# A change to a kernel

A Trainium2 kernel in Tile. Each change is traced through the code before it is run; then its result is given, and at the end why.

## The inputs

The reference program's inputs, by name, type and shape:

~~~text
x: float32 [8, 512, 512]
ctx_2048: float32 [8, 64, 512]
mask_BxS2_ik0: int32 [8, 64]
g_xattn: float32 [1]
g_ffn: float32 [1]
L0_xattn_Wq: float32 [512, 512]
L0_xattn_bq: float32 [512]
L0_xattn_Wk: float32 [512, 512]
L0_xattn_bk: float32 [512]
L0_xattn_Wv: float32 [512, 512]
L0_xattn_bv: float32 [512]
L0_xattn_Wo: float32 [512, 512]
L0_xattn_bo: float32 [512]
L0_xattn_ln_gamma: float32 [512]
L0_xattn_ln_beta: float32 [512]
L0_xattn_residual_scale: float32 []
L0_ffn_gate_w: float32 [2048, 512]
L0_ffn_gate_b: float32 [2048]
L0_ffn_val_w: float32 [2048, 512]
L0_ffn_val_b: float32 [2048]
L0_ffn_out_w: float32 [512, 2048]
L0_ffn_out_b: float32 [512]
~~~

## The kernel

This version passes the check below. Parts that the changes do not touch are left out, as marked.

~~~python
import math
from contextlib import ExitStack
import concourse.bass as bass
import concourse.tile as tile
from concourse import mybir
from concourse.masks import make_identity
from concourse._compat import with_exitstack
F32 = mybir.dt.float32
BF16 = mybir.dt.bfloat16
I32 = mybir.dt.int32
U8 = mybir.dt.uint8
AF = mybir.ActivationFunctionType
ALU = mybir.AluOpType
AX = mybir.AxisListType
P = 128
# ... lines 16 to 22 left out
def common_path(
# ... lines 24 to 42 left out
    gate_w: bass.AP,
    val_w: bass.AP,
    gv_rows: bass.AP,
    out_w: bass.AP,
    out_b: bass.AP,
    out: bass.AP,
):
    nc = tc.nc
    NT, D = x.shape
    T, B = mask.shape
    S = NT // B
    F = gate_w.shape[1]
    NH = 16
    HD = D // NH
    DC = D // P
    FC = F // P
    ST = S // P
    CT = B * T // P
    NW = 512
    ROWS = 32
    rsqrt_hd = 1.0 / max(math.sqrt(HD), 1e-8)
    assert D == NW and HD == 32 and T == 64 and DC == 4 and ST == 4 and F == 4 * NW
# ... lines 65 to 77 left out
    const = ctx.enter_context(tc.tile_pool(name="const", bufs=1))
    xpool = ctx.enter_context(tc.tile_pool(name="xpool", bufs=1))
    work = ctx.enter_context(tc.tile_pool(name="work", bufs=1))
    psum = ctx.enter_context(tc.tile_pool(name="psum", bufs=4, space=bass.MemoryType.PSUM))
    psum4 = ctx.enter_context(tc.tile_pool(name="psum4", bufs=4, space=bass.MemoryType.PSUM))
    dram = ctx.enter_context(tc.tile_pool(name="dram", bufs=2, space=bass.MemoryType.DRAM))
# ... lines 84 to 105 left out
    for c in range(DC):
        nc.sync.dma_start(out=cT_in[c], in_=cxT[c * P : (c + 1) * P, :])
        nc.sync.dma_start(out=wk_sb[c], in_=wk[c * P : (c + 1) * P, :])
    bk_sb = const.tile([P, DC], F32, name="bk_sb")
    nc.sync.dma_start(out=bk_sb, in_=bk)
    xt = {}
# ... lines 112 to 118 stand in the diff
    for hh in range(2):
        nc.sync.dma_start(out=mask_i[hh * T : (hh + 1) * T, :], in_=mask)
    scal = const.tile([P, 3], F32, name="scal")
    for i, v in enumerate((g_xattn, g_ffn, rs_in)):
        bcast(v, scal[:, i : i + 1])
    nc.sync.dma_start(out=wv_sb, in_=wv.rearrange("(c p) o -> p c o", p=P))
# ... lines 125 to 131 left out
    bet_bc = const.tile([P, D], F32, name="bet_bc")
    bcast(ln_beta, bet_bc)
    bo_bc = const.tile([P, D], F32, name="bo_bc")
    ob_bc = const.tile([P, D], F32, name="ob_bc")
# ... lines 136 to 138 left out
    most = const.tile([P, B], F32, name="most")
    def constants():
        nc.vector.tensor_copy(attend_f, mask_i)
        nc.vector.tensor_scalar(attend_f, attend_f, 0.5, None, ALU.is_gt)
        nc.vector.tensor_scalar(esc, attend_f, rsqrt_hd, None, ALU.mult)
        nc.vector.tensor_scalar(esh, attend_f, 50.0, -50.0, ALU.mult, ALU.add)
# ... lines 145 to 150 stand in the diff
        ps = bank()
        nc.tensor.matmul(ps[:, 0:B], ones, attend_f, start=True, stop=True)
        nc.vector.tensor_scalar(most, ps[:, 0:B], 0.5, 1e21, ALU.is_lt, ALU.mult)
        nc.vector.tensor_scalar(most, most, 1e9, None, ALU.add)
    tg = const.tile([P, 2], F32, name="tg")
    rs = const.tile([P, 2], F32, name="rs")
# ... lines 157 to 159 left out
    def rsqrt(dst, var, n=1):
        nc.vector.tensor_scalar(dst, var, EPS, None, ALU.add)
        nc.gpsimd.tensor_tensor(dst, dst, mhalf[:, :n], ALU.pow)
    st_ = {}
    def ln1_stats(b, *ts):
        if b >= B:
            return
        if 0 in ts:
            mv = work.tile([P, ST, 2], F32, tag="ln1_mv", name="ln1_mv", bufs=2)
            rstd = work.tile([P, ST], F32, tag="ln1_r", name="ln1_r", bufs=2)
            st_[b, "ln1"] = mv, rstd
        mv, rstd = st_[b, "ln1"]
        for t in ts:
            st = work.tile([P, 6], F32, tag="ln1_st", name="ln1_st", bufs=2)
            nc.vector.bn_stats(st, xt[b * ST + t])
# ... lines 175 to 180 stand in the diff
        mv, rstd = st_[b, "ln1"]
        for t in ts:
            src = xt[b * ST + t]
            hs = work.tile([P, D], F32, tag="hs", name="hs", bufs=2)
# ... lines 185 to 192 stand in the diff
        if 0 in ts:
            st_[b, "hT"] = work.tile([P, DC, S], F32, tag="hT", name="hT")
        for t in ts:
            hs = st_[b, "hs", t]
            ps = bank()
            for c in range(DC):
                nc.tensor.transpose(ps[:, c * P : (c + 1) * P], hs[:, c * P : (c + 1) * P], ident)
            nc.scalar.copy(
                st_[b, "hT"][:, :, t * P : (t + 1) * P], ps.rearrange("p (c t) -> p c t", c=DC)
            )
    def queries(b, o):
        if b >= B:
            return
        hT = st_[b, "hT"]
        ps = bank()
        for c in range(DC):
            nc.tensor.matmul(
                ps, wq_sb[:, c, o * P : (o + 1) * P], hT[:, c, :],
                start=(c == 0), stop=(c == DC - 1),
            )
        qT = work.tile([P, S], F32, tag="qT", name="qT", bufs=DC)
        nc.scalar.activation(qT, ps, AF.Identity, bias=bq_sb[:, o : o + 1])
        st_[b, "qT", o] = qT
    def pair_up(b):
        src = vtok[(b % 2) * T : (b % 2 + 1) * T, b // 2, :].rearrange(
            "p (a e j r d) -> p e r a j d", e=2, j=2, r=2, d=HD
        )
        for q in range(2):
            dst = vx[b % 2][q * T : (q + 1) * T].rearrange("p (a e) j d -> p e a j d", e=2)
            for e in range(2):
                nc.gpsimd.tensor_copy(dst[:, e], src[:, e, q ^ e])
    def scores(b, a, pool, tag, prpool=work, prtag="prob"):
        banks = [pool.tile([P, NW], F32, tag=tag, name=tag) for _ in range(4)]
        for e in range(2):
            o = 2 * a + e
            for r, ps in enumerate(banks):
                rows = slice(r * HD, (r + 1) * HD)
                q = r % 2 ^ e
                nc.tensor.matmul(
                    ps[q * T : (q + 1) * T, :],
                    kT[rows, o, b * T : (b + 1) * T], st_[b, "qT", o][rows, :],
                    start=True, stop=True,
                )
        prs = []
        for ps in banks:
            pr = prpool.tile([P, S], F32, tag=prtag, name=prtag, bufs=4)
            nc.scalar.activation(
                pr, ps, AF.Exp, scale=esc[:, b : b + 1], bias=esh[:, b : b + 1]
            )
            prs.append(pr)
        st_[b, "pr", a] = prs
    def sums(b, a):
        banks = bank(), bank()
        for q, ps in enumerate(banks):
            for r, pr in enumerate(st_[b, "pr", a]):
                rows = slice(q * T, (q + 1) * T)
                nc.tensor.matmul(
                    ps[r * HD : (r + 1) * HD, :], ones[rows, :HD], pr[rows, :],
                    start=True, stop=True,
                )
        den = work.tile([P, 2, S], F32, tag="den", name="den", bufs=1)
        for q, ps in enumerate(banks):
            nc.scalar.copy(den[:, q, :], ps)
        rows = dram.tile([4, 2 * S], F32, tag="rows", name="rows")
        nc.sync.dma_start(out=rows, in_=den[0:P:HD].rearrange("r q n -> r (q n)"))
        dense = work.tile([P, S // 16], F32, tag="dense", name="dense", bufs=2)
        nc.sync.dma_start(out=dense, in_=rows.rearrange("r (c n) -> (r c) n", n=S // 16))
        st_[b, "dense", a] = dense
    def spread(b, a):
        if a == 0:
            st_[b, "rden"] = work.tile([P, 2, S // 16], F32, tag="rden", name="rden", bufs=2)
        rden = st_[b, "rden"][:, a, :]
        nc.vector.reciprocal(rden, st_[b, "dense", a])
        over = dram.tile([4, 2, S], F32, tag="over", name="over")
        nc.sync.dma_start(
            out=over.rearrange("r q s -> r (q s)").rearrange("r (c n) -> (r c) n", n=S // 16),
            in_=rden,
        )
        R = work.tile([P, 2, S], F32, tag="R", name="R", bufs=1)
        for r in range(4):
            nc.sync.dma_start(
                out=R[r * HD : (r + 1) * HD], in_=over[r].partition_broadcast(HD)
            )
        st_[b, "R", a] = R
    def values(b, a):
        prs, R = st_[b, "pr", a], st_[b, "R", a]
        banks = bank(), bank()
        for e in range(2):
            for r in range(4):
                q = r % 2 ^ e
                rows = slice(q * T, (q + 1) * T)
                nc.tensor.matmul(
                    banks[q][r * HD : (r + 1) * HD, :],
                    vx[b % 2][rows, 2 * a + e, r // 2, :], prs[r][rows, :],
                    start=True, stop=True,
                )
        for q, ps in enumerate(banks):
            cT = work.tile([P, S], F32, tag="cT", name="cT", bufs=DC)
            nc.vector.tensor_tensor(cT, ps, R[:, q, :], ALU.mult)
            st_[b, "cT", 2 * a + q] = cT
    def check_sums(b):
        r = st_[b, "rden"].rearrange("p a n -> p (a n)")
        ok = work.tile([P, 2 * S // 16], F32, tag="ok", name="ok", bufs=1)
        nc.vector.tensor_scalar(ok, r, most[:, b : b + 1], None, ALU.is_le)
        nc.vector.scalar_tensor_tensor(
            ok, r, 2e-22, ok, ALU.is_ge, ALU.mult, accum_out=nok[:, b : b + 1]
        )
    def project_out(b, t):
        mv = mvall[:, b * ST + t, :]
        ps = bank()
        for c in range(DC):
            nc.tensor.matmul(
                ps, st_[b, "cT", c][:, t * P : (t + 1) * P], wo_sb[:, c, :],
                start=(c == 0), stop=(c == DC - 1),
            )
        if t == 0:
            st_[b, "d"] = work.tile([P, ST, D], F32, tag="d", name="d")
        d = st_[b, "d"][:, t, :]
        nc.vector.tensor_tensor(d, ps, bo_bc, ALU.add)
        st = work.tile([P, 6], F32, tag="lnd_st", name="lnd_st", bufs=2)
        nc.vector.bn_stats(st, d)
        nc.vector.bn_aggr(mv, st)
        nc.vector.scalar_tensor_tensor(d, d, mv[:, 0:1], gam_bc, ALU.subtract, ALU.mult)
    def add_delta(b):
        a = work.tile([P, ST], F32, tag="lnd_a", name="lnd_a", bufs=2)
        nc.vector.tensor_scalar(
            a, mvall[:, b * ST : (b + 1) * ST, 1], rs[:, 1:2], None, ALU.mult
        )
        rsqrt(a, a, ST)
        nc.vector.tensor_scalar(a, a, rs[:, 0:1], None, ALU.mult)
        for t in range(ST):
            xs = xt[b * ST + t]
            nc.vector.scalar_tensor_tensor(
                xs, st_[b, "d"][:, t, :], a[:, t : t + 1], xs, ALU.mult, ALU.add
            )
    def verdict():
# ... lines 329 to 331 left out
        nc.vector.tensor_reduce(chk[:, 0:1], ok, AX.X, ALU.min)
        for i, t in enumerate((mvall.rearrange("p t s -> p (t s)"), ksum)):
            fin = work.tile([P, t.shape[1]], F32, tag=f"fin{i}", name=f"fin{i}")
            nc.vector.tensor_scalar(fin, t, 0.0, 0.0, ALU.mult, ALU.is_equal)
            nc.vector.tensor_reduce(chk[:, i + 1 : i + 2], fin, AX.X, ALU.min)
        nc.vector.tensor_reduce(chk[:, 3:4], chk[:, 0:3], AX.X, ALU.add)
# ... lines 338 to 341 left out
        nc.tensor.matmul(ps[:, 0:1], ones, st_["chk"][:, 3:4], start=True, stop=True)
        nc.vector.tensor_copy(bad, ps[:, 0:1])
    FP8 = mybir.dt.float8e4
    weights = {}
    gw = const.tile([P, 3], F32, name="gw")
# ... lines 347 to 367 stand in the diff
        )
    def mean(i, name):
        _, half, acc = st_[name]
        tot = stage.tile([P, 1], F32, tag="tot", name="tot", bufs=2)
        nc.vector.tensor_reduce(tot, acc, AX.X, ALU.add)
        ps = bank()
        nc.tensor.matmul(ps[:, 0:1], ones, tot, start=True, stop=True)
        g = gw[:, i : i + 1]
        nc.vector.tensor_scalar(g, ps[:, 0:1], 1.0 / (F * D), 1e-5, ALU.mult, ALU.max)
        nc.vector.tensor_scalar(half[:, 0:1], g, 0.5, None, ALU.mult)
        nc.vector.tensor_scalar(half[:, 1:2], g, -0.5, None, ALU.mult)
        nc.vector.reciprocal(half[:, 2:3], g)
    def ternary(name, q, rounded):
        part, half, _ = st_[name]
        flat = weights[name].rearrange("p c n -> p (c n)").rearrange("p (q m) -> p q m", q=DC)
        if rounded:
            w = part[q]
            nc.scalar.activation(w, w, AF.Identity, scale=half[:, 2:3], bias=magic)
            nc.scalar.activation(flat[:, q, :], w, AF.Sign, bias=nmagic, saturate=False)
            return
        neg = stage.tile([P, F], BF16, tag="wneg", name="wneg")
        nc.vector.tensor_scalar(neg, part[q], half[:, 1:2], None, ALU.is_lt)
        nc.vector.scalar_tensor_tensor(
            flat[:, q, :], part[q], half[:, 0:1], neg, ALU.is_gt, ALU.subtract, saturate=False
        )
    brow = const.tile([4 * ROWS, 2, NW], BF16, name="brow")
    def bias_load():
# ... lines 395 to 426 stand in the diff
        if step == 0:
            mv = work.tile([P, ST, 2], F32, tag="ln2_mv", name="ln2_mv", bufs=2)
            rstd = work.tile([P, ST], F32, tag="ln2_r", name="ln2_r", bufs=2)
            nm = work.tile([P, ST], F32, tag="ln2_n", name="ln2_n", bufs=2)
            gx = work.tile([P, ST], F32, tag="x_g", name="x_g", bufs=2)
            st_[b, "ln2"] = mv, rstd, nm, gx
        mv, rstd, nm, gx = st_[b, "ln2"]
        if step < 2:
            for i in range(2 * step, 2 * step + 2):
                st = work.tile([P, 6], F32, tag="ln2_st", name="ln2_st", bufs=2)
                nc.vector.bn_stats(st, xt[b * ST + i])
# ... lines 438 to 442 left out
        if step == 2:
            for i in range(ST):
                xs = xt[b * ST + i]
                h2 = fp.tile([P, D], F32, tag="h2", name="h2", bufs=ST + 1)
                nc.scalar.activation(h2, xs, AF.Identity, bias=nm[:, i : i + 1])
                nc.gpsimd.tensor_tensor(xs, xs, ob_bc, ALU.add)
                st_[b, "h2", i] = h2
            return
        if step < 5:
            for i in range(2 * step - 6, 2 * step - 4):
                nc.vector.tensor_reduce(
                    gx[:, i : i + 1], st_[b, "h2", i], AX.X, ALU.max, apply_absolute_value=True
# ... lines 455 to 458 left out
        s = fp.tile([P, ST], F32, tag="x_s", name="x_s", bufs=2)
        nc.vector.reciprocal(s, gx)
        nc.vector.tensor_tensor(rstd, rstd, s, ALU.mult)
        sgv = fp.tile([P, 2, ST], F32, tag="sgv", name="sgv", bufs=2)
        for i in range(2):
            nc.vector.tensor_scalar(sgv[:, i, :], gx, unit[:, i : i + 1], None, ALU.mult)
        ub = fp.tile([P, ST, 3], BF16, tag="ub", name="ub", bufs=2)
        ur = fp.tile([P, ST], F32, tag="ur", name="ur", bufs=2)
        nc.vector.tensor_copy(ub[:, :, 0], s)
        nc.vector.tensor_tensor(ur, s, ub[:, :, 0], ALU.subtract)
        nc.vector.tensor_copy(ub[:, :, 1], ur)
        nc.vector.tensor_tensor(ub[:, :, 2], ur, ub[:, :, 1], ALU.subtract)
        for r in range(4):
            nc.gpsimd.tensor_copy(
                u[:, :, r * ROWS : r * ROWS + 9].rearrange("p g (j i) -> p g j i", i=3),
                ub.unsqueeze(3).to_broadcast([P, ST, 3, 3]),
            )
        uT = fp.tile([P, ST, P], BF16, tag="uT", name="uT", bufs=2)
        nc.sync.dma_start_transpose(out=uT, in_=u.rearrange("p g k -> p (g k)"))
        st_[b, "in"] = rstd, sgv, uT
    def ffn_in(b, i):
        h2, s = st_[b, "h2", i], st_[b, "in"][0]
        nc.scalar.activation(h2, h2, AF.Identity, scale=s[:, i : i + 1], bias=magic)
        xq = fp.tile([P, D], BF16, tag="xq", name="xq", bufs=2)
        nc.vector.tensor_scalar(xq, h2, MAGIC, None, ALU.subtract)
        xqT = fp.tile([P, DC, P], BF16, tag="xqT", name="xqT", bufs=2)
# ... lines 485 to 487 left out
    def ffn_mid(b, i, jj, pool=psum4, tag="four"):
        xqT, sgv, uT = st_[b, "xqT", i], *st_[b, "in"][1:]
        if jj == 0:
            st_[b, "h", i] = fp.tile([P, F], F32, tag="h", name="h", bufs=2)
        h = st_[b, "h", i]
        four = [pool.tile([P, NW], F32, tag=tag, name=tag) for _ in range(4)]
        for r, ps in enumerate(four):
            rows = slice(r * ROWS, (r + 1) * ROWS)
            nc.tensor.matmul(ps, uT[rows, i, :], brow[rows, jj, :], start=True, stop=False)
        for r, ps in enumerate(four):
            cols = slice((2 * jj + r // 2) * NW, (2 * jj + r // 2 + 1) * NW)
            w = weights["val" if r % 2 else "gate"]
# ... lines 500 to 503 left out
        for k in range(2):
            cols = slice((2 * jj + k) * NW, (2 * jj + k + 1) * NW)
            gate = fp.tile([P, NW], F32, tag="gate", name="gate", bufs=3)
            nc.scalar.activation(gate, four[2 * k], AF.Silu, scale=sgv[:, 0, i : i + 1])
            nc.vector.scalar_tensor_tensor(
                h[:, cols], four[2 * k + 1], sgv[:, 1, i : i + 1], gate, ALU.mult, ALU.mult
            )
    def ffn_quant(b, i):
        h = st_[b, "h", i]
        gx = fp.tile([P, 1], F32, tag="h_g", name="h_g", bufs=4)
        nc.vector.tensor_reduce(gx, h, AX.X, ALU.max, apply_absolute_value=True)
        nc.vector.tensor_scalar(gx, gx, 1e-5, 1.0 / QMAX, ALU.max, ALU.mult)
        s = fp.tile([P, 1], F32, tag="h_s", name="h_s", bufs=4)
        nc.vector.reciprocal(s, gx)
        so = fp.tile([P, 1], F32, tag="so", name="so", bufs=4)
# ... lines 519 to 521 left out
    def ffn_quant2(b, i):
        h, s = st_[b, "h", i], st_[b, "h_s", i]
        for half in range(2):
            cols = slice(half * F // 2, (half + 1) * F // 2)
            hq = fp.tile([P, F // 2], BF16, tag="hq", name="hq", bufs=2)
            nc.scalar.activation(h[:, cols], h[:, cols], AF.Identity, scale=s, bias=magic)
            nc.vector.tensor_scalar(hq, h[:, cols], MAGIC, None, ALU.subtract)
            late = b * ST + i - (B - 2) * ST
            pool, tag, bufs = (work, "prob", 4) if late > 0 and late % 3 else (fp, "hqT", 2)
            hqT = pool.tile([P, FC // 2, P], BF16, tag=tag, name="hqT", bufs=bufs)
            nc.sync.dma_start_transpose(out=hqT, in_=hq)
            st_[b, "hqT", i, half] = hqT
    def ffn_out(b, i):
        t = b * ST + i
        ps = bank()
        for c in range(FC):
            hqT = st_[b, "hqT", i, c // (FC // 2)]
            nc.tensor.matmul(
                ps, hqT[:, c % (FC // 2), :], weights["out"][:, c, :],
                start=(c == 0), stop=(c == FC - 1),
            )
        o = fp.tile([P, D], F32, tag="o", name="o", bufs=2)
        nc.vector.scalar_tensor_tensor(o, ps, st_[b, "so", i], xt[t], ALU.mult, ALU.add)
# ... lines 545 to 556 stand in the diff
            nc.tensor.matmul(
# ... lines 558 to 572 stand in the diff
            nc.tensor.matmul(
                ps, cT_in[c][:, t * P : (t + 1) * P], wv_sb[:, c, :],
                start=(c == 0), stop=(c == DC - 1),
            )
        nc.vector.tensor_tensor(vtok[:, t, :], ps, bv_bc, ALU.add)
        magnitude("gate", t)
    for r in range(4):
        src = wo.rearrange("(c g p) n -> g p c n", g=4, p=HD)[r]
        dst = wo_sb[r * HD : (r + 1) * HD]
        if r % 2 == 0:
            nc.sync.dma_start(out=dst, in_=src)
            continue
# ... lines 585 to 594 stand in the diff
        if done[name] < len(tiles):
            part(*tiles[done[name]])
            done[name] += 1
    def tile_in():
        take("in", ffn_in)
    def tile_mid(half, *home):
        ffn_mid(*tiles[done["mid"]], half, *home)
        done["mid"] += half
    def tile_max():
        take("max", ffn_quant)
    def tile_quant():
# ... lines 606 to 705 stand in the diff
        ln1_stats(b + 1, 3)
        add_delta(b - 1)
        tile_quant()
        tile_mid(0)
        tile_in()
        sums(b, 0)
        if b > 2:
            queries(b, 2)
        ln1(b + 1, 0, 1)
        ffn_stats(b - 1, 0)
        if b > 2:
            queries(b, 3)
        ffn_stats(b - 1, 1)
        tile_mid(1)
        spread(b, 0)
        ln1_turn(b + 1, 0, 1)
        ln1(b + 1, 2, 3)
        tile_max()
        tile_out()
        load_x((b + 2) * ST)
        tile_quant()
        values(b, 0)
        ln1_turn(b + 1, 2, 3)
        tile_mid(0)
        ffn_stats(b - 1, 2)
        scores(b, 1, psum, "bank")
        ffn_stats(b - 1, 3)
        tile_in()
        tile_mid(1)
        sums(b, 1)
        ffn_stats(b - 1, 4)
        queries(b + 1, 0)
        tile_max()
        tile_out()
        load_x((b + 2) * ST + 1)
        tile_quant()
        ffn_stats(b - 1, 5)
        tile_mid(0)
        spread(b, 1)
        queries(b + 1, 1)
        tile_in()
        tile_mid(1)
        ln1_stats(b + 2, 0)
        tile_max()
        tile_out()
        load_x((b + 2) * ST + 2)
        tile_quant()
        values(b, 1)
        tile_mid(0)
        ln1_stats(b + 2, 1)
        if b + 1 < B:
            pair_up(b + 1)
        project_out(b, 0)
        tile_in()
        project_out(b, 1)
        tile_out()
        load_x((b + 2) * ST + 3)
        project_out(b, 2)
        check_sums(b)
# ... lines 765 to 772 stand in the diff
    tile_max()
    late(0)
    tile_quant()
    tile_in()
    late(1)
    add_delta(B - 1)
# ... lines 779 to 781 left out
    late(0)
    tile_in()
    ffn_stats(B - 1, 0)
    ffn_stats(B - 1, 1)
    late(1)
    ffn_stats(B - 1, 2)
    tile_max()
    tile_quant()
    ffn_stats(B - 1, 3)
    late(0)
    ffn_stats(B - 1, 4)
    late(1)
    ffn_stats(B - 1, 5)
# ... lines 795 to 799 left out
    for i in range(ST):
        late(0)
        tile_in()
        late(1)
# ... lines 804 to 814 left out
def general_path(
# ... lines 816 to 833 left out
    gate_w: bass.AP,
    gate_b: bass.AP,
    val_w: bass.AP,
    val_b: bass.AP,
    out_w: bass.AP,
    out_b: bass.AP,
    out: bass.AP,
):
    nc = tc.nc
    NT, D = x.shape
    T, B = mask.shape
    S = NT // B
    F = gate_b.shape[0]
    NH = 16
    HD = D // NH
    DC = D // P
    FC = F // P
    ST = S // P
    NTILE = NT // P
    CT = B * T // P
    NW = 512
# ... lines 855 to 857 left out
    const = ctx.enter_context(tc.tile_pool(name="const", bufs=1))
# ... lines 859 to 874 left out
    xt = [
        x_lo.tile([P, D], F32, tag=f"x{i}", name=f"x{i}") for i in range(N_LO * ST)
    ]
    def load_x(b):
        for t in range(b * ST, (b + 1) * ST):
            nc.sync.dma_start(out=xt[t], in_=x[t * P : (t + 1) * P, :])
    def rsqrt(dst, var, n=1):
        nc.vector.tensor_scalar(dst, var, EPS, None, ALU.add)
        nc.gpsimd.tensor_tensor(dst, dst, mhalf[:, :n], ALU.pow)
    def nan_to_num(dst, src, pool):
        neg = pool.tile([P, D], F32, tag="clean_neg", name="clean_neg")
        fin = pool.tile([P, D], U8, tag="clean_fin", name="clean_fin")
        nc.vector.tensor_scalar(dst, src, FLT_MAX, LIM, ALU.is_gt, ALU.mult)
        nc.vector.tensor_scalar(neg, src, -FLT_MAX, -LIM, ALU.is_lt, ALU.mult)
        nc.vector.tensor_tensor(dst, dst, neg, ALU.add)
        nc.vector.tensor_scalar(fin, src, 0.0, 0.0, ALU.mult, ALU.is_equal)
        nc.vector.copy_predicated(dst, fin, src)
    attn = ExitStack()
    apool = attn.enter_context(tc.tile_pool(name="apool", bufs=1))
    work = attn.enter_context(tc.tile_pool(name="work", bufs=1))
# ... lines 895 to 908 left out
    load_x(0)
# ... lines 910 to 929 left out
    bet_bc = apool.tile([P, D], F32, name="bet_bc")
    bcast(ln_beta, bet_bc)
# ... lines 932 to 936 left out
    nc.vector.tensor_scalar(hi, hi, -bound, None, ALU.add)
    tg = const.tile([P, 2], F32, name="tg")
    nc.scalar.activation(tg, scal[:, 0:2], AF.Tanh)
# ... lines 940 to 942 left out
    nc.vector.tensor_scalar(gam_bc, gam_bc, tg[:, 0:1], None, ALU.mult)
    nc.vector.tensor_scalar(bet_bc, bet_bc, tg[:, 0:1], None, ALU.mult)
    def layernorm_stats(src, tag):
        st = work.tile([P, 6], F32, tag=f"{tag}_st", name=f"{tag}_st", bufs=2)
        nc.vector.bn_stats(st, src)
# ... lines 948 to 950 left out
    def ln1(b):
        hT = work.tile([P, DC, S], F32, tag="T8", name="hT")
        for t in range(ST):
            src = xt[b * ST + t]
            mv = layernorm_stats(src, "ln1")
            rstd = work.tile([P, 1], F32, tag="ln1_r", name="ln1_r", bufs=4)
            rsqrt(rstd, mv[:, 1:2])
            hs = work.tile([P, D], F32, tag="hs", name="hs", bufs=2)
            nc.vector.tensor_scalar(hs, src, mv[:, 0:1], rstd, ALU.subtract, ALU.mult)
            nc.gpsimd.tensor_tensor(src, src, bet_bc, ALU.add)
            ps = bank()
            for c in range(DC):
                nc.tensor.transpose(ps[:, c * P : (c + 1) * P], hs[:, c * P : (c + 1) * P], ident)
            nc.scalar.copy(
                hT[:, :, t * P : (t + 1) * P], ps.rearrange("p (c t) -> p c t", c=DC)
            )
        return hT
    def queries(hT):
        qT = work.tile([P, DC, S], F32, tag="qT", name="qT")
        for o in range(DC):
            ps = bank()
            for c in range(DC):
                nc.tensor.matmul(
                    ps, wq_sb[:, c, o * P : (o + 1) * P], hT[:, c, :],
                    start=(c == 0), stop=(c == DC - 1),
                )
            raw = work.tile([P, S], F32, tag="raw", name="q_raw", bufs=2)
            nc.scalar.activation(raw, ps, AF.Identity, bias=bq_sb[:, o : o + 1])
            nan_to_num(qT[:, o, :], raw, work)
        return qT
    def pair_up(b):
        for h in range(P // HD):
            rows = slice(h * HD, (h + 1) * HD)
            nc.gpsimd.tensor_copy(
                kp[rows, :, (h % 2) * T : (h % 2 + 1) * T], kT[rows, :, b * T : (b + 1) * T]
            )
        src = vtok[(b % 2) * T : (b % 2 + 1) * T, b // 2, :].rearrange(
            "p (n h d) -> p n h d", h=2, d=HD
        )
        for hh in range(2):
            nc.scalar.copy(vp[hh * T : (hh + 1) * T, :, hh, 0:HD], src[:, :, hh, :])
    def attend(b, qT):
        ctok = work.tile([P, ST, D], F32, tag="ctok", name="ctok")
        for o in range(DC):
            pr = work.tile([P, 2, S], F32, tag="prob", name="prob", bufs=2)
            for j in range(2):
                rows = slice(j * 2 * HD, (j + 1) * 2 * HD)
                ps = bank()
                nc.tensor.matmul(ps, kp[rows, o, :], qT[rows, o, :], start=True, stop=True)
# ... lines 1000 to 1002 left out
            for half in range(2):
                ps = bank()
                pc = ps[:, : 4 * 2 * (HD + 1)].rearrange("p (t n d) -> p t n d", t=2, d=HD + 1)
                for i in range(2):
                    t = half * 2 + i
# ... lines 1008 to 1015 left out
                nc.vector.reciprocal(rden, pc[:, :, :, HD : HD + 1])
                nc.vector.tensor_tensor(
                    ctok[:, half * 2 : half * 2 + 2, o * P : (o + 1) * P].rearrange(
# ... lines 1019 to 1037 left out
    def project_out(b, cT):
        for t in range(ST):
            ps = bank()
            for c in range(DC):
                nc.tensor.matmul(
                    ps, cT[:, c, t * P : (t + 1) * P], wo_sb[:, c, :],
                    start=(c == 0), stop=(c == DC - 1),
                )
            raw = work.tile([P, D], F32, tag="raw", name="d_raw", bufs=2)
            nc.vector.tensor_tensor(raw, ps, bo_bc, ALU.add)
            d = work.tile([P, D], F32, tag="d", name="d", bufs=2)
            nan_to_num(d, raw, work)
            mv = layernorm_stats(d, "lnd")
            a = work.tile([P, 1], F32, tag="lnd_a", name="lnd_a", bufs=4)
            nc.vector.tensor_scalar(a, mv[:, 1:2], rs[:, 1:2], None, ALU.mult)
            rsqrt(a, a)
            nc.vector.tensor_scalar(a, a, rs[:, 0:1], None, ALU.mult)
            nc.vector.scalar_tensor_tensor(d, d, mv[:, 0:1], gam_bc, ALU.subtract, ALU.mult)
            xs = xt[b * ST + t]
            nc.vector.scalar_tensor_tensor(xs, d, a, xs, ALU.mult, ALU.add)
    weights = {}
    gw = const.tile([P, 3], F32, name="gw")
    def ternary(i, name, w, chunks):
        dst = wtern.tile([P, chunks, F * DC // chunks], BF16, name=f"{name}_tern")
        weights[name] = dst
        per = chunks // DC
        flat = dst.rearrange("p c n -> p (c n)").rearrange("p (q m) -> p q m", q=DC)
        part = []
        acc = stage.tile([P, DC], F32, tag="acc", name="acc", bufs=2)
        for q in range(DC):
            raw = stage.tile([P, F], F32, tag="wraw", name="wraw", bufs=DC)
            nc.sync.dma_start(
                out=raw.rearrange("p (c n) -> p c n", c=per),
                in_=w[q * per * P : (q + 1) * per * P, :].rearrange("(c p) n -> p c n", p=P),
            )
            nc.scalar.activation(flat[:, q, :], raw, AF.Abs, accum_out=acc[:, q : q + 1])
            part.append(raw)
        tot = stage.tile([P, 1], F32, tag="tot", name="tot", bufs=2)
        nc.vector.tensor_reduce(tot, acc, AX.X, ALU.add)
        ps = bank()
        nc.tensor.matmul(ps[:, 0:1], ones, tot, start=True, stop=True)
        g = gw[:, i : i + 1]
        nc.vector.tensor_scalar(g, ps[:, 0:1], 1.0 / (F * D), 1e-5, ALU.mult, ALU.max)
        half = stage.tile([P, 2], F32, tag="half", name="half", bufs=2)
        nc.vector.tensor_scalar(half[:, 0:1], g, 0.5, None, ALU.mult)
        nc.vector.tensor_scalar(half[:, 1:2], g, -0.5, None, ALU.mult)
        for q in range(DC):
            neg = stage.tile([P, F], BF16, tag="wneg", name="wneg", bufs=1)
            nc.vector.tensor_scalar(neg, part[q], half[:, 1:2], None, ALU.is_lt)
            nc.vector.scalar_tensor_tensor(
                flat[:, q, :], part[q], half[:, 0:1], neg, ALU.is_gt, ALU.subtract
# ... lines 1089 to 1098 left out
    for o in range(DC):
# ... lines 1100 to 1105 left out
        raw = work.tile([P, D], F32, tag="raw", name="k_raw", bufs=2)
        nc.scalar.activation(raw, ps, AF.Identity, bias=bk_sb[:, o : o + 1])
        nan_to_num(kT[:, o, :], raw, work)
    for t in range(CT):
# ... lines 1110 to 1115 left out
        raw = work.tile([P, D], F32, tag="raw", name="v_raw", bufs=2)
        nc.vector.tensor_tensor(raw, ps, bv_bc, ALU.add)
        nan_to_num(vtok[:, t, :], raw, work)
    kv.close()
    staging = ExitStack()
    stage = staging.enter_context(tc.tile_pool(name="stage", bufs=1, side="right"))
    for b in range(B):
        if b == N_LO - 1:
            staging.close()
            x_hi = ctx.enter_context(tc.tile_pool(name="x_hi", bufs=1, side="right"))
            for i in range(N_LO * ST, NTILE):
                xt.append(x_hi.tile([P, D], F32, tag=f"x{i}", name=f"x{i}"))
        if b + 1 < B:
            load_x(b + 1)
        if b == 0:
            hT = ln1(0)
        pair_up(b)
        qT = queries(hT)
        if b == 0:
            ternary(0, "gate", gate_w, DC)
        ctok = attend(b, qT)
        if b == 0:
            ternary(1, "val", val_w, DC)
        cT = ctx_T(ctok)
        project_out(b, cT)
        if b == 1:
            ternary(2, "out", out_w, FC)
        if b + 1 < B:
            hT = ln1(b + 1)
    attn.close()
    fp = ctx.enter_context(tc.tile_pool(name="fp", bufs=1))
    gb_bc = fp.tile([P, F], F32, name="gb_bc")
    bcast(gate_b, gb_bc)
    vb_bc = fp.tile([P, F], F32, name="vb_bc")
    bcast(val_b, vb_bc)
    ob_bc = fp.tile([P, D], F32, name="ob_bc")
    bcast(out_b, ob_bc)
    nc.vector.tensor_scalar(ob_bc, ob_bc, tg[:, 1:2], None, ALU.mult)
    unit = fp.tile([P, 3], F32, name="unit")
    nc.vector.tensor_scalar(unit, gw, 1.0 / QMAX, None, ALU.mult)
    nc.vector.tensor_scalar(unit[:, 2:3], unit[:, 2:3], tg[:, 1:2], None, ALU.mult)
    wg, wv_t, wo_t = weights["gate"], weights["val"], weights["out"]
    def scale_of(src, tag):
        gx = fp.tile([P, 1], F32, tag=f"{tag}_g", name=f"{tag}_g", bufs=4)
        nc.vector.tensor_reduce(gx, src, AX.X, ALU.max, apply_absolute_value=True)
        nc.vector.tensor_scalar(gx, gx, 1e-5, None, ALU.max)
        s = fp.tile([P, 1], F32, tag=f"{tag}_s", name=f"{tag}_s", bufs=4)
        nc.vector.reciprocal(s, gx)
        nc.vector.tensor_scalar(s, s, QMAX, None, ALU.mult)
        return gx, s
    def ffn_in(t):
        xs = xt[t]
        st = fp.tile([P, 6], F32, tag="ln2_st", name="ln2_st", bufs=2)
        nc.vector.bn_stats(st, xs)
        mv = fp.tile([P, 2], F32, tag="ln2_mv", name="ln2_mv", bufs=2)
        nc.vector.bn_aggr(mv, st)
        rstd = fp.tile([P, 1], F32, tag="ln2_r", name="ln2_r", bufs=2)
        rsqrt(rstd, mv[:, 1:2])
        h2 = fp.tile([P, D], F32, tag="h2", name="h2", bufs=2)
        nc.vector.tensor_scalar(h2, xs, mv[:, 0:1], rstd, ALU.subtract, ALU.mult)
        nc.gpsimd.tensor_tensor(xs, xs, ob_bc, ALU.add)
        gx, s = scale_of(h2, "x")
        sgv = fp.tile([P, 2], F32, tag="sgv", name="sgv", bufs=4)
        nc.vector.tensor_scalar(sgv, unit[:, 0:2], gx, None, ALU.mult)
        nc.vector.tensor_scalar(h2, h2, s, MAGIC, ALU.mult, ALU.add)
        xq = fp.tile([P, D], BF16, tag="xq", name="xq", bufs=2)
        nc.vector.tensor_scalar(xq, h2, MAGIC, None, ALU.subtract)
# ... lines 1183 to 1188 left out
    def ffn_mid(xqT, sgv):
        h = fp.tile([P, F], F32, tag="h", name="h", bufs=3)
        for j in range(F // NW):
# ... lines 1192 to 1202 left out
            val = fp.tile([P, NW], F32, tag="val", name="val", bufs=4)
# ... lines 1204 to 1247 left out
):
    nc = tc.nc
    with tc.tile_pool(name="flag", bufs=1) as flag:
# ... lines 1251 to 1260 left out
):
# ... lines 1262 to 1265 left out
    B, S, D = x.shape
# ... lines 1267 to 1273 left out
    def rows_of(*biases):
        rows = np.zeros((2, len(biases), 32, 2, 512), np.float32)
# ... lines 1276 to 1316 left out
~~~

## The check

Each version is built for the chip and then run in the instruction-level simulator with its race detector on. The run must end, and the outputs must be finite and agree with the reference within bounds. A version can fail by a data race, a semaphore race, a deadlock, NaN or inf, wrong values, a read of memory that it has not written, or a refusal by the build. The simulator fills memory that was never written with NaN and refuses most reads of bytes that still belong to an earlier tile. Tile gives a tile its slot at its first write; tiles of one tag take their slots in the order in which the code first writes them, while other ready work may be reordered; a deadlock over slots is found when the kernel is built.

## Change 1, to the kernel above

~~~diff
--- before.py
+++ after.py
@@ -112,7 +112,7 @@
     def load_x(*ts):
         for t in ts:
             if t < B * ST:
-                xt[t] = xpool.tile([P, D], F32, tag="x", name="x", bufs=16)
+                xt[t] = xpool.tile([P, D], F32, tag=f"x{t // ST % 4}", name="x", bufs=ST)
                 nc.sync.dma_start(out=xt[t], in_=x[t * P : (t + 1) * P, :])
     load_x(*range(ST))
     mask_i = const.tile([P, B], I32, name="mask_i")
@@ -145,6 +145,7 @@
         nc.scalar.activation(tg, scal[:, 0:2], AF.Tanh)
         nc.vector.tensor_scalar(rs[:, 0:1], scal[:, 2:3], 0.0, RES_SCALE_MAX, ALU.max, ALU.min)
         nc.vector.tensor_tensor(rs[:, 1:2], rs[:, 0:1], rs[:, 0:1], ALU.mult)
+    def gated_rows():
         nc.vector.tensor_scalar(gam_bc, gam_bc, tg[:, 0:1], None, ALU.mult)
         nc.vector.tensor_scalar(bet_bc, bet_bc, tg[:, 0:1], None, ALU.mult)
     def sum_bounds():
@@ -175,6 +176,10 @@
             nc.vector.bn_aggr(mv[:, t, :], st)
         if ST - 1 in ts:
             rsqrt(rstd, mv[:, :, 1], ST)
+    def add_beta(b, *ts):
+        for t in ts:
+            src = xt[b * ST + t]
+            nc.gpsimd.tensor_tensor(src, src, bet_bc, ALU.add)
     def ln1(b, *ts):
         if b >= B:
             return
@@ -185,8 +190,9 @@
             nc.vector.tensor_scalar(
                 hs, src, mv[:, t, 0:1], rstd[:, t : t + 1], ALU.subtract, ALU.mult
             )
-            nc.gpsimd.tensor_tensor(src, src, bet_bc, ALU.add)
             st_[b, "hs", t] = hs
+            if b:
+                add_beta(b, t)
     def ln1_turn(b, *ts):
         if b >= B:
             return
@@ -347,21 +353,27 @@
     unit = const.tile([P, 3], F32, name="unit")
     for name, chunks in (("gate", DC), ("val", DC), ("out", FC)):
         weights[name] = const.tile([P, chunks, F * DC // chunks], FP8, name=f"{name}_tern")
-    def ternary_load(name, w, chunks):
+    def ternary_load(name, *parts):
+        w, chunks = {"gate": (gate_w, DC), "val": (val_w, DC), "out": (out_w, FC)}[name]
+        if name not in st_:
+            acc = stage.tile([P, DC], F32, tag="acc", name="acc", bufs=2)
+            half = stage.tile([P, 3], F32, tag="half", name="half", bufs=2)
+            st_[name] = {}, half, acc
         per = chunks // DC
-        part = []
-        for q in range(DC):
-            raw = stage.tile([P, F], F32, tag="wraw", name="wraw", bufs=DC)
+        for q in parts:
+            raw = stage.tile([P, F], F32, tag="wraw", name="wraw", bufs=DC + 1)
             nc.sync.dma_start(
                 out=raw.rearrange("p (c n) -> p c n", c=per),
                 in_=w[q * per * P : (q + 1) * per * P, :].rearrange("(c p) n -> p c n", p=P),
             )
-            part.append(raw)
-        acc = stage.tile([P, DC], F32, tag="acc", name="acc", bufs=2)
-        half = stage.tile([P, 3], F32, tag="half", name="half", bufs=2)
-        st_[name] = part, half, acc
-    def magnitude(name, q):
+            st_[name][0][q] = raw
+    def magnitude(name, q, vector=False):
         part, _, acc = st_[name]
+        if vector:
+            nc.vector.tensor_reduce(
+                acc[:, q : q + 1], part[q], AX.X, ALU.add, apply_absolute_value=True
+            )
+            return
         junk = stage.tile([P, F], FP8, tag="junk", name="junk")
         nc.scalar.activation(
             junk, part[q], AF.Abs, accum_out=acc[:, q : q + 1], saturate=False
@@ -395,32 +407,31 @@
         bt = stage.tile([P, 2 * NW], F32, tag="bt", name="bt")
         nc.sync.dma_start(out=bt, in_=gv_rows)
         st_["bt"] = bt
-    def bias_rows():
-        bt = st_["bt"]
-        rg = stage.tile([P, 1], F32, tag="rg", name="rg")
-        m3 = stage.tile([P, 3], F32, tag="m3", name="m3")
-        for r in range(4):
-            rows = slice(r * ROWS, (r + 1) * ROWS)
-            nc.vector.reciprocal(rg[rows, :], gw[rows, r % 2 : r % 2 + 1])
+    later = const.tile([P, 2], F32, name="later")
+    def later_rows():
+        m3 = work.tile([P, 3], F32, tag="m3", name="m3")
         for i in range(3):
             nc.vector.tensor_reduce(
                 m3[:, i : i + 1],
                 ident.rearrange("p (r k) -> p r k", k=ROWS)[:, :, i : i + 7 : 3],
                 AX.XY, ALU.add,
             )
+        nc.vector.tensor_tensor(m3[:, 1:2], m3[:, 1:2], m3[:, 2:3], ALU.add)
+        nc.vector.tensor_scalar(later, m3[:, 1:3], -1.0, None, ALU.mult)
+    def bias_rows():
+        bt = st_["bt"]
+        rg = stage.tile([P, 1], F32, tag="rg", name="rg")
+        for r in range(4):
+            rows = slice(r * ROWS, (r + 1) * ROWS)
+            nc.vector.reciprocal(rg[rows, :], gw[rows, r % 2 : r % 2 + 1])
         nc.vector.tensor_scalar(bt, bt, rg, None, ALU.mult)
-        flat = brow.rearrange("p j n -> p (j n)")
-        for i in range(3):
+        for i in range(2):
             bp = stage.tile([P, 2 * NW], BF16, tag="wneg", name="bp")
             nc.vector.tensor_copy(bp, bt)
-            if i < 2:
-                nc.vector.tensor_tensor(bt, bt, bp, ALU.subtract)
-            if i == 0:
-                nc.vector.tensor_scalar(flat, bp, m3[:, 0:1], None, ALU.mult)
-            else:
-                nc.vector.scalar_tensor_tensor(
-                    flat, bp, m3[:, i : i + 1], flat, ALU.mult, ALU.add
-                )
+            nc.vector.scalar_tensor_tensor(
+                bt, bp, later[:, i : i + 1], bt, ALU.mult, ALU.add
+            )
+        nc.vector.tensor_copy(brow.rearrange("p j n -> p (j n)"), bt)
     u = const.tile([P, ST, P], BF16, name="u")
     nc.gpsimd.memset(u, 0.0)
     def ffn_stats(b, step):
@@ -545,12 +556,15 @@
         nc.sync.dma_start(out=out[t * P : (t + 1) * P, :], in_=o)
     staging, fp = ExitStack(), None
     stage = staging.enter_context(tc.tile_pool(name="stage", bufs=1, side="right"))
-    ternary_load("gate", gate_w, DC)
     load_x(*range(ST, 2 * ST))
+    ternary_load("gate", *range(DC))
     bias_load()
     bcast(bo, bo_bc)
     bcast(out_b, ob_bc)
+    ternary_load("val", 0)
+    later_rows()
     ln1_stats(0, *range(ST))
+    constants()
     kbanks = [bank() for _ in range(DC)]
     for c in range(DC):
         for o in range(DC):
@@ -558,15 +572,17 @@
                 kbanks[o], wk_sb[c][:, o * P : (o + 1) * P], cT_in[c],
                 start=(c == 0), stop=(c == DC - 1),
             )
+    ln1(0, 0, 1)
     for o in range(DC):
         nc.scalar.activation(
             kT[:, o, :], kbanks[o], AF.Identity, bias=bk_sb[:, o : o + 1],
             accum_out=ksum[:, o : o + 1],
         )
-    constants()
-    for t in range(0, ST, 2):
-        ln1(0, t, t + 1)
-        ln1_turn(0, t, t + 1)
+    ln1_turn(0, 0, 1)
+    ln1(0, 2, 3)
+    ln1_turn(0, 2, 3)
+    gated_rows()
+    add_beta(0, *range(ST))
     for t in range(CT):
         ps = bank()
         for c in range(DC):
@@ -585,10 +601,6 @@
         for q in range(2):
             nc.sync.dma_start(out=dst[:, q::2, :], in_=src[:, 1 - q :: 2, :])
     pair_up(0)
-    ln1_stats(1, *range(ST))
-    queries(0, 0)
-    queries(0, 1)
-    mean(0, "gate")
     tiles = [(f, i) for f in range(B) for i in range(ST)]
     done = {"in": 0, "mid": 0, "max": 0, "quant": 0, "out": 0}
     def take(name, part):
@@ -606,100 +618,107 @@
         take("quant", ffn_quant2)
     def tile_out():
         take("out", ffn_out)
-    def attend_first():
+    def opening():
+        nonlocal fp
+        late = xpool, "x3"
+        ln1_stats(1, *range(ST))
+        queries(0, 0)
+        mean(0, "gate")
+        ternary("gate", 0, False)
+        ternary("gate", 1, True)
+        queries(0, 1)
+        ternary("gate", 2, False)
+        queries(0, 2)
         scores(0, 0, psum4, "four")
-        ternary("gate", 0, False)
-        queries(0, 2)
-        ternary("gate", 1, True)
+        queries(0, 3)
+        ternary_load("val", 1, 2)
         sums(0, 0)
+        ternary("gate", 3, False)
+        ternary_load("val", 3)
         ln1(1, 0, 1)
-        queries(0, 3)
-        ternary("gate", 2, False)
-        ternary("gate", 3, True)
-        ternary_load("val", val_w, DC)
-        scores(0, 1, psum4, "four", stage, "prob2")
         ln1_turn(1, 0, 1)
         ln1(1, 2, 3)
+        ln1_turn(1, 2, 3)
+        ternary_load("out", 0)
+        magnitude("val", 0, True)
+        scores(0, 1, psum4, "four", *late)
+        nc.vector.tensor_scalar(ob_bc, ob_bc, tg[:, 1:2], None, ALU.mult)
+        queries(1, 0)
         spread(0, 0)
-        ln1_turn(1, 2, 3)
+        magnitude("val", 1, True)
+        magnitude("val", 2)
         sums(0, 1)
-        queries(1, 0)
-        magnitude("val", 0)
-        magnitude("val", 1)
         queries(1, 1)
-        magnitude("val", 2)
-        magnitude("val", 3)
+        magnitude("val", 3, True)
+        mean(1, "val")
+        values(0, 0)
+        ternary("val", 0, False)
+        queries(1, 2)
+        ternary("val", 1, True)
+        scores(1, 0, psum4, "four")
         spread(0, 1)
-        values(0, 0)
-        mean(1, "val")
+        ternary("val", 2, False)
+        queries(1, 3)
+        ternary("val", 3, True)
+        ternary_load("out", 1, 2, 3)
+        load_x(*range(2 * ST, 3 * ST))
         values(0, 1)
-        ternary("val", 0, False)
-        ternary("val", 1, True)
+        sums(1, 0)
+        magnitude("out", 0)
+        project_out(0, 0)
+        bias_rows()
+        magnitude("out", 1)
+        project_out(0, 1)
+        ln1_stats(2, *range(ST))
         pair_up(1)
-        project_out(0, 0)
-        ternary("val", 2, False)
-        ternary("val", 3, True)
-        ternary_load("out", out_w, FC)
-        load_x(*range(2 * ST, 3 * ST))
-        for t in range(1, ST):
-            project_out(0, t)
-        sum_bounds()
-        check_sums(0)
-    def attend_second(b):
-        nonlocal fp
-        scores(b, 0, psum4, "four")
-        add_delta(b - 1)
-        ln1_stats(b + 1, *range(ST))
-        queries(b, 2)
-        sums(b, 0)
-        ffn_stats(b - 1, 0)
-        ffn_stats(b - 1, 1)
-        queries(b, 3)
-        ln1(b + 1, 0, 1)
-        magnitude("out", 0)
-        magnitude("out", 1)
-        scores(b, 1, psum4, "four", stage, "prob2")
-        ln1_turn(b + 1, 0, 1)
-        ln1(b + 1, 2, 3)
-        spread(b, 0)
-        sums(b, 1)
-        ln1_turn(b + 1, 2, 3)
+        spread(1, 0)
+        scores(1, 1, psum4, "four", *late)
+        ln1(2, 0, 1)
         magnitude("out", 2)
         magnitude("out", 3)
-        queries(b + 1, 0)
-        bias_rows()
-        queries(b + 1, 1)
-        spread(b, 1)
-        values(b, 0)
+        project_out(0, 2)
+        ln1_turn(2, 0, 1)
+        ln1(2, 2, 3)
+        project_out(0, 3)
+        ln1_turn(2, 2, 3)
+        check_sums(0)
         mean(2, "out")
-        values(b, 1)
+        values(1, 0)
         ternary("out", 0, False)
         ternary("out", 1, True)
-        ternary("out", 2, False)
+        sums(1, 1)
+        add_delta(0)
+        queries(2, 0)
+        ternary("out", 2, True)
         ternary("out", 3, True)
-        nc.vector.tensor_scalar(ob_bc, ob_bc, tg[:, 1:2], None, ALU.mult)
+        ffn_stats(0, 0)
+        ffn_stats(0, 1)
+        queries(2, 1)
+        spread(1, 1)
         nc.vector.tensor_copy(unit, gw)
         nc.vector.tensor_scalar(unit[:, 2:3], unit[:, 2:3], tg[:, 1:2], None, ALU.mult)
         staging.close()
         fp = ctx.enter_context(tc.tile_pool(name="fp", bufs=1, side="right"))
+        ffn_stats(0, 2)
+        queries(2, 2)
+        values(1, 1)
         load_x(*range(3 * ST, 4 * ST))
-        ffn_stats(b - 1, 2)
-        project_out(b, 0)
-        pair_up(b + 1)
-        ffn_stats(b - 1, 3)
-        project_out(b, 1)
-        ffn_stats(b - 1, 4)
-        ffn_stats(b - 1, 5)
-        project_out(b, 2)
+        ffn_stats(0, 3)
+        project_out(1, 0)
+        ffn_stats(0, 4)
+        ffn_stats(0, 5)
+        pair_up(2)
+        queries(2, 3)
         tile_in()
-        project_out(b, 3)
-        queries(b + 1, 2)
-        queries(b + 1, 3)
+        project_out(1, 1)
         tile_in()
+        project_out(1, 2)
+        sum_bounds()
+        check_sums(1)
+        project_out(1, 3)
         tile_mid(0)
         tile_mid(1)
-        check_sums(b)
-        ln1_stats(b + 2, 0, 1, 2)
+        ln1_stats(3, 0, 1, 2)
     def attend(b):
         scores(b, 0, psum, "bank")
         tile_max()
@@ -765,8 +784,7 @@
         project_out(b, 3)
         tile_mid(1)
         ln1_stats(b + 2, 2)
-    attend_first()
-    attend_second(1)
+    opening()
     for b in range(2, B):
         attend(b)
     late = lambda half: tile_mid(half, *((psum, "bank") if half else ()))
~~~

### Trace

1. The diff, hunk by hunk.
 - `load_x`: one tag "x" with 16 bufs becomes four tags `x{t // ST % 4}` with `bufs=ST`.
 - `constants()`: loses the `gam_bc` and `bet_bc` scalings, which move to the new `gated_rows()`.
 - `add_beta` is new; `ln1` calls it only for b > 0.
 - `ternary_load` loads chosen parts; tag "wraw" goes from DC to DC + 1 bufs; `magnitude` gains a vector form.
 - `bias_rows`: masks move to `later_rows()` and the const tile `later`; m3 moves to `work`; brow becomes one copy of bt.
 - Prologue: val part 0, `later_rows`, `constants` and `ln1(0, 0, 1)` move earlier; `gated_rows()` and `add_beta(0, ...)` come after the turns.
 - `ln1_stats(1)`, `queries(0, 0..1)` and `mean(0, "gate")` move out of the prologue.
 - `attend_first` and `attend_second(1)` merge into `opening()`, which touches tags prob, x3, qT, hT, cT, den, dense, rden, R, four, bank, and `most`, `nok`, `ob_bc`, `unit`.
 - The calls at the end are renamed.

2. x slots. Frames 0, 1, 2 and 3 take x0, x1, x2 and x3, four tiles each. Frame 4 returns to x0 just as the 16-slot rotation would. x3 is also used by `late = xpool, "x3"`: `scores(0, 1)` puts four [P, 512] F32 tiles there. They are read by `sums(0, 1)` and `values(0, 1)`. `scores(1, 1)` takes the same four afterwards; their readers are `sums(1, 1)` and `values(1, 1)`. Then comes `load_x(*range(3 * ST, 4 * ST))`, directly after `values(1, 1)`. Each claimant follows the last reader of the previous one; shapes match because S = 512 = D. No cycle.

3. beta and gates. Does `add_beta(0)` change x before the statistics or hs read it? `ln1(0, ...)` for all four tiles stands earlier in the code, and Tile orders the write after those reads. `bet_bc` is scaled in `gated_rows()` just before. `gam_bc` is first read in `project_out(0, 0)`, much later. `add_beta` on gpsimd has both operands in SBUF, which is legal. Closed.

4. wraw with 5 slots. gate 0..3 and val 0 fill all five. `ternary_load("val", 1, 2)` needs gate 0 and 1, whose `ternary` calls come earlier. val 3 needs gate 2, already done; out 0 needs gate 3, also done above it. out 1, 2, 3 take the slots of val 0, 1, 2, all after `ternary("val", 3, True)`. acc and half have two slots: out's acc is first written at `magnitude("out", 0)`, after `mean(0, "gate")`; out's half is written in `mean(2, "out")`, after gate's ternary calls. No wait goes forward.

5. bias arithmetic. `later[:, 0]` is minus the sum of masks 1 and 2, `later[:, 1]` is minus mask 2. Trip 0: rows of kind 0 keep bt, the others subtract bp. Trip 1: only kind 2 subtracts again. The bf16 copy then gives first, second and third pieces by row kind, as the removed three-pass sum did. `ident` must exist before `later_rows()`; its construction lies in left-out lines, but the next transposes need it as well. gw column 1 comes from `mean(1, "val")`, which precedes `bias_rows()`.

6. Attention tags in `opening()`.
 - hT has one slot: `ln1_turn(1, 0, 1)` follows `queries(0, 3)`; `ln1_turn(2, 0, 1)` follows `queries(1, 3)`.
 - qT has four: `queries(1, 0)` follows `scores(0, 0)`, `queries(1, 2)` follows `scores(0, 1)`, `queries(2, 0)` follows `scores(1, 0)`, `queries(2, 2)` follows `scores(1, 1)`.
 - prob has four in work: `scores(1, 0)` follows `values(0, 0)`.
 - R has one: `spread(0, 1)` follows `values(0, 0)`, `spread(1, 0)` follows `values(0, 1)`, `spread(1, 1)` follows `values(1, 0)`.
 - cT has four: `values(1, 0)` follows `project_out(0, 3)`.
 - dense has two: `sums(1, 0)` needs `spread(0, 0)`, earlier; `sums(1, 1)` needs `spread(0, 1)`, earlier.
 - hs has two: each pair is turned before the next pair is made.
 - kbanks hold all four bank slots while `ln1(0, 0, 1)` runs, and that call takes no bank; the kT activations free them before `ln1_turn`.
 No deadlock over slots appears.

7. vx and the FFN inputs. `pair_up(1)` writes vx[1] before `values(1, 0)`; `pair_up(2)` writes vx[0] after `values(0, 1)`. `ob_bc` is scaled before `ffn_stats(0, 2)` reads it. `fp` exists from the `staging.close()` lines, before `ffn_stats(0, 2)`. `unit` is scaled before `tile_in` and the later stats steps.

8. `most`. Who writes it before its first read? The tile is `most = const.tile([P, B], F32, name="most")`. Its writers are `nc.vector.tensor_scalar(most, ps[:, 0:B], 0.5, 1e21, ALU.is_lt, ALU.mult)` and the add after it. Both sit in the body of `def sum_bounds():`, which the diff context shows starting after the bet_bc line. `constants()` therefore does not write `most`, and neither does the new `gated_rows()`.
 The reader is `nc.vector.tensor_scalar(ok, r, most[:, b : b + 1], None, ALU.is_le)` in `check_sums`.

9. Order of the calls. The old text had `sum_bounds()` directly before `check_sums(0)` in `attend_first`. Both lines are removed. In `opening()`, `check_sums(0)` stands after `ln1_turn(2, 2, 3)` and before `mean(2, "out")`. The only added `sum_bounds()` stands after `project_out(1, 2)`, before `check_sums(1)`. Could another call come earlier? The prologue hunks call `constants()` and `gated_rows()`, not `sum_bounds()`. The left-out lines between the definitions and the prologue would be the only other place, and the passing code called it beside `check_sums(0)`.
 So `check_sums(0)` reads `most[:, 0:1]` when nothing has written it. Dependencies follow code order, so Tile sees a read with no producer and makes the later write wait for that read. Reordering cannot cure it: the read has to come first.

10. What that read meets. A tile gets its slot at its first write, so at this read `most` has no written bytes. At best the memory is the simulator's NaN fill used as a per-partition scalar; otherwise the tile without a slot is refused. Either way the fault is a read of memory never written. The comparison could mask the NaN into 0, and `nok` would then report bad sums, but the access itself is already the fault.

11. Weighing. Slots, masks and reuse of x3 close. The read of `most` in `check_sums(0)` ahead of `sum_bounds()` is certain on every schedule and ranks first. The forecast is a failure by reading unwritten memory; NaN in a later value is a weaker alternative.

Verdict before the run: it reads memory that it has not written, or goes out of bounds (chance of passing: 5 in 100).

### Result

The version read memory that it had not written, or went out of bounds.

~~~text
RuntimeError: Attempt to read data for sbuf tensor most_143 (id: 42) accessed memory that's uninitialized
~~~

## Trying a fix

Steps 8 to 10 found this fault: `most_143 (id: 42)` is the const tile `most`, which `check_sums(0)` reads before `opening()` reaches `sum_bounds()`. The repair moves that one call directly ahead of `check_sums(0)`, after `constants()` has filled `attend_f`; every later reader is then covered.

~~~diff
--- before.py
+++ after.py
@@ -682,4 +682,5 @@
         project_out(0, 3)
         ln1_turn(2, 2, 3)
+        sum_bounds()
         check_sums(0)
         mean(2, "out")
@@ -714,5 +715,4 @@
         tile_in()
         project_out(1, 2)
-        sum_bounds()
         check_sums(1)
         project_out(1, 3)
~~~

With the call moved, both writes of `most` precede its first read in code order, so Tile makes `check_sums(0)` wait for them. The call still runs once and claims one `bank` slot, now between `ln1_turn(2, 2, 3)` and `mean(2, "out")`, where the earlier banks' readers already stand above it. No tile grows. The remaining risk is a second fault hidden behind the stopped run, in the reordered bias arithmetic or the x3 reuse; both traced sound. Chance of passing: 88 in 100.

The patched version passed the check.

The run confirms that writing `most` ahead of `check_sums(0)` closes the fault and that the check finds no second fault behind it; the patched version was not run on a chip. The patch cures the fault by moving one call, and keeps the rest of the change. It gives up only the later place of `sum_bounds()`: its matmul and two vector operations now stand before `mean(2, "out")` in code order. Neither hunk was run alone.

## Why change 1 failed

The deciding rule, that in straight code, as here, a vector operation's read of a tile needs an earlier write in code order, comes from the message and the order of the calls. In the kernel before the change, the removed `attend_first` called `sum_bounds()` directly before `check_sums(0)`; that order protected the read.

On a chip, not run, the comparison would use whatever bytes lay there, so frame 0's `nok` would be meaningless; what follows from the verdict stands in left-out lines.

The trace in hindsight. Steps 8 and 9 decided it and hold: step 8 places the writers of `most`, and step 9 finds the order of the calls. Step 9 set aside an earlier call in unseen lines, and the message confirms that none had written `most`. Step 10 left two outcomes open; the read was refused for uninitialized memory, so its branch of a NaN used as the scalar was not reached, and the message does not speak of a missing slot, its other branch. Step 6's remark on kbanks and the try's count of one `bank` slot rest on the left-out body of `bank()`, and step 5 relies on left-out lines for `ident`. Step 5 is also too broad where it lets all rows outside kind 0 subtract `bp` and equates the copy with the removed sum: in rows 9 to 31 of each group of 32 all three masks are 0, so these rows keep `bt`, where the removed code wrote 0. The printed lines fill `u` only in columns 0 to 8 of each group and leave the rest at the memset's 0, so those rows add nothing to the matmul as long as `bt` is finite there. The x3 reuse and the slot orders are supported by the patched version, which keeps them and passes.

To carry over. When a schedule of helper calls is merged or reshuffled, check for each tile filled by one helper and read by another that the filling call still stands before the first reading call, including the reader's first trip.
